# A change to a kernel

A Trainium2 kernel in Tile. Each change is traced through the code before it is run; then its result is given, and at the end why.

## The inputs

The reference program's inputs, by name, type and shape:

~~~text
x: float32 [4, 512, 512]
ctx_2048: float32 [4, 1024, 512]
mask_BxS2_bk0: bool [4, 1024]
g_xattn: float32 [2]
g_ffn: float32 [2]
L0_ffn_router_w: float32 [8, 512]
L0_ffn_wg: float32 [8, 512, 512]
L0_ffn_wu: float32 [8, 512, 512]
L0_ffn_wd: float32 [8, 512, 512]
L1_xattn_Wq: float32 [512, 512]
L1_xattn_bq: float32 [512]
L1_xattn_Wk: float32 [512, 512]
L1_xattn_bk: float32 [512]
L1_xattn_Wv: float32 [512, 512]
L1_xattn_bv: float32 [512]
L1_xattn_Wo: float32 [512, 512]
L1_xattn_bo: float32 [512]
L1_ffn_w1: float32 [8, 512, 2048]
L1_ffn_b1: float32 [8, 2048]
L1_ffn_w2: float32 [8, 2048, 512]
L1_ffn_b2: float32 [8, 512]
~~~

## The kernel

This version passes the check below. Parts that the changes do not touch are left out, as marked.

~~~python
from contextlib import ExitStack
import concourse.bass as bass
import concourse.tile as tile
from concourse import mybir
from concourse.masks import make_identity
from concourse._compat import with_exitstack
FP = mybir.dt.float32
BF = mybir.dt.bfloat16
F8 = mybir.dt.float8e4
U8 = mybir.dt.uint8
U32 = mybir.dt.uint32
AF = mybir.ActivationFunctionType
ALU = mybir.AluOpType
AX = mybir.AxisListType
PSUM = bass.MemoryType.PSUM
P = 128
MAGIC = 12582912.0
NEG = -1.0e30
LN_EPS = 1e-5
# ... lines 20 to 47 left out
):
    nc = tc.nc
    B, S, D = x.shape
    M = mem.shape[1]
    E = wgT.shape[0]
    F = w1.shape[2]
    NT = S // P
    NK = D // P
    NM = M // P
# ... lines 57 to 59 left out
    CAP = S // E
    HALF = 512
    def pool(stack, name, bufs=1, side=None, space=None):
# ... lines 63 to 68 left out
    const = pool(ctx, "const")
    xpool = pool(ctx, "xres")
    ident = const.tile([P, P], FP, tag="ident", name="ident")
    make_identity(nc, ident)
    ident_bf = const.tile([P, P], BF, tag="ident_bf", name="ident_bf")
    nc.vector.tensor_copy(ident_bf, ident)
    ones = const.tile([P, P], FP, tag="ones", name="ones")
    nc.gpsimd.memset(ones, 1.0)
    magic = const.tile([P, 1], FP, tag="magic", name="magic")
    nc.gpsimd.memset(magic, MAGIC)
    iota_e = const.tile([P, E], FP, tag="iota_e", name="iota_e")
    for e in range(E):
        nc.gpsimd.memset(iota_e[:, e : e + 1], float(e))
    xs = []
    for b in range(B):
        xt = xpool.tile([P, NT, D], FP, tag=f"x{b}", name=f"x{b}")
        xs.append(xt)
    gates = const.tile([P, 4], FP, tag="gates", name="gates")
    graw = const.tile([P, 4], FP, tag="graw", name="graw")
    nc.gpsimd.dma_start(out=graw[:, 0:2], in_=g_xattn.to_broadcast([P, 2]))
    nc.gpsimd.dma_start(out=graw[:, 2:4], in_=g_ffn.to_broadcast([P, 2]))
    gate_x0, gate_x1 = gates[:, 0:1], gates[:, 1:2]
    gate_f0, gate_f1 = gates[:, 2:3], gates[:, 3:4]
    rT = const.tile([P, NK, E], FP, tag="rT", name="rT")
    nc.gpsimd.dma_start(out=rT, in_=routerT.rearrange("(k p) e -> p k e", p=P))
    bq_t = const.tile([P, NK], FP, tag="bq", name="bq_t")
    nc.gpsimd.dma_start(out=bq_t, in_=bq)
    bk_t = const.tile([P, NK], FP, tag="bk", name="bk_t")
    nc.gpsimd.dma_start(out=bk_t, in_=bk)
    bv_t = const.tile([P, NK], FP, tag="bv", name="bv_t")
    nc.gpsimd.dma_start(out=bv_t, in_=bv)
    bo_t = const.tile([P, D], FP, tag="bo", name="bo_t")
# ... lines 101 to 106 stand in the diff
        if j == 0:
            mv_of[b] = stat.tile([P, NT, 2], FP, tag="mv", name=f"mv_{tag}_{b}", bufs=6)
# ... lines 109 to 137 stand in the diff
            nc.vector.tensor_copy(dst, src)
        else:
            nc.scalar.copy(dst, src)
    ET = mybir.EngineType
    NQ = B * NT
    NS = NQ + E - 1
    RW = 2 * D + 4
    ROOM = NQ * P
    sort_stack = ctx.enter_context(ExitStack())
    sortp = pool(sort_stack, "sort", side="right")
    sst = pool(sort_stack, "sort_stat", bufs=3, side="right")
    tern_d = tc.dram_tile([E * P, 3 * NK * D], U8, name="tern_d")
    rows_d = tc.dram_tile([E * ROOM, RW], U8, name="rows_d")
    y_d = tc.dram_tile([NS * P, D], FP, name="y_d")
    wmean = sortp.tile([P, 3, E], FP, tag="wmean", name="wmean")
    oh_all = sortp.tile([P, NQ, E], BF, tag="oh_all", name="oh_all")
    rank_all = sortp.tile([P, NQ], FP, tag="rank_all", name="rank_all")
    ws_all = sortp.tile([P, 2, NS], FP, tag="ws_all", name="ws_all")
    widx = sortp.tile([P, NS], U32, tag="widx", name="widx")
    ridx = sortp.tile([P, NS], U32, tag="ridx", name="ridx")
    pos = const.tile([P, NQ], U32, tag="pos", name="pos")
    earlier = sortp.tile([P, P], BF, tag="earlier", name="earlier")
    nc.gpsimd.memset(earlier, 1.0)
    nc.gpsimd.affine_select(
        out=earlier, in_=earlier, compare_op=ALU.is_gt, fill=0.0, base=0,
        pattern=[[1, P]], channel_multiplier=-1,
    )
    ones_b = sortp.tile([P, P], BF, tag="ones_b", name="ones_b")
    nc.gpsimd.memset(ones_b, 1.0)
    room_e = sortp.tile([P, E], FP, tag="room_e", name="room_e")
    for e in range(E):
        nc.gpsimd.memset(room_e[:, e : e + 1], float(e * ROOM))
    lane = sortp.tile([P, 1], FP, tag="lane", name="lane")
    nc.gpsimd.iota(
# ... lines 172 to 192 stand in the diff
    def add_row(b, j, eng):
        xt = xs[b][:, j, :]
        eng.tensor_tensor(xt, xt, back_of.pop((b, j)), ALU.add)
    late_stack = ctx.enter_context(ExitStack())
    memc = pool(late_stack, "memc")
    w3p = pool(late_stack, "w3")
    mem_stack = ctx.enter_context(ExitStack())
    memp = pool(mem_stack, "mem", bufs=2)
    w3_all = w3p.tile([P, 4, NK * D], FP, tag="w3", name="w3_all")
    def ln_tile(n, tag):
        b, j = place_of(n)
        bn = sst.tile([P, 6], FP, tag="bn", name=f"bn_{tag}_{n}")
        nc.vector.bn_stats(bn, xs[b][:, j, :])
        mv = sst.tile([P, 2], FP, tag="mv1", name=f"mv_{tag}_{n}")
        nc.vector.bn_aggr(mv, bn)
        ve = sst.tile([P, 1], FP, tag="ve1", name=f"ve_{tag}_{n}")
        nc.vector.tensor_scalar(ve, mv[:, 1:2], LN_EPS, None, ALU.add)
        lv = sst.tile([P, 1], FP, tag="lv1", name=f"lv_{tag}_{n}")
        nc.scalar.activation(lv, mv[:, 1:2], AF.Ln, bias=eps_t)
        r0 = sst.tile([P, 1], FP, tag="r01", name=f"r0_{tag}_{n}")
        nc.scalar.activation(r0, lv, AF.Exp, scale=-0.5)
        q0 = sst.tile([P, 1], FP, tag="q01", name=f"q0_{tag}_{n}")
        nc.vector.tensor_scalar(q0, r0, r0, ve, ALU.mult, ALU.mult)
        q1 = sst.tile([P, 1], FP, tag="q11", name=f"q1_{tag}_{n}")
        nc.vector.tensor_scalar(q1, q0, -0.5, 1.5, ALU.mult, ALU.add)
        rstd = sst.tile([P, 1], FP, tag=f"rs1{tag}", name=f"rstd_{tag}_{n}", bufs=4)
        nc.vector.tensor_scalar(rstd, q1, r0, None, ALU.mult)
        return mv, rstd
    def normalise_tile(dst, n, mv, rstd):
        b, j = place_of(n)
        nc.vector.tensor_scalar(
            dst, xs[b][:, j, :], mv[:, 0:1], rstd, ALU.subtract, ALU.mult
        )
    with ExitStack() as st:
        rawp = pool(st, "raw")
        wk = pool(st, "a_work", bufs=2)
        ps_s = pool(st, "a_ps_s", bufs=1, space=PSUM)
        ps_p = pool(st, "a_ps_p", bufs=2, space=PSUM)
        ps_1 = pool(st, "a_ps_1", bufs=1, space=PSUM)
# ... lines 232 to 235 left out
        mem_of, raw_of, asum_of, xn_of, xnT_of, pr_of, prT_of, s_of = (
            {}, {}, {}, {}, {}, {}, {}, {}
        )
        oh_sum = None
# ... lines 240 to 259 left out
            t = memp.tile([P, NK, M], FP, tag="memT", name=f"memT_{b}", bufs=1)
            m = memp.tile([P, NM, D], FP, tag="mem", name=f"mem_{b}")
# ... lines 262 to 277 left out
            t = memp.tile([P, NM, D], FP, tag="mem", name=f"mem_{b}")
            nc.sync.dma_start(out=t, in_=mem[b].rearrange("(c p) d -> p c d", p=P))
            mem_of[p][1] = t
        def set_mask(p):
            mk8 = mem_of[p][2]
            bias = wk.tile([P, M], FP, tag="mbias", name=f"mbias_{p}")
# ... lines 284 to 291 left out
        def weight_load(q, eng=nc.sync):
# ... lines 293 to 332 left out
        def prepare(n):
            mv, rstd = ln_tile(n, "a")
            xn = wk.tile([P, D], FP, tag="xn", name=f"a_xn_{n}")
            normalise_tile(xn, n, mv, rstd)
            xn_of[n] = xn
        def turn_x(n):
            xn = xn_of.pop(n)
            tp = ps_1.tile([P, NK, P], FP, tag="tpx", name=f"a_tp_{n}")
            for k in range(NK):
                nc.tensor.transpose(tp[:, k, :], xn[:, bass.ts(k, P)], ident)
            xnT = wk.tile([P, NK, P], FP, tag="xnT", name=f"a_xnT_{n}")
            nc.scalar.copy(xnT, tp)
            xnT_of[n] = xnT
        def scores(n):
            xnT, memT_t = xnT_of.pop(n), mem_of[n // NT][0]
            s_ps = ps_s.tile([P, M], FP, tag="s", name=f"a_s_{n}")
            for h in range(M // HALF):
                for k in range(NK):
                    nc.tensor.matmul(
                        s_ps[:, bass.ts(h, HALF)], lhsT=xnT[:, k, :],
                        rhs=memT_t[:, k, bass.ts(h, HALF)],
# ... lines 354 to 356 left out
        def softmax(n):
            bias = mem_of[n // NT][3]
            pr = wk.tile([P, M], FP, tag="pr", name=f"a_pr_{n}")
            mx = sst.tile([P, 1], FP, tag="mx", name=f"a_mx_{n}")
            nc.vector.tensor_tensor_reduce(
                out=pr, in0=s_of.pop(n), in1=bias, scale=scale0, scalar=-3.0e38,
                op0=ALU.add, op1=ALU.max, accum_out=mx,
            )
            nmx = sst.tile([P, 1], FP, tag="nmx", name=f"a_nmx_{n}")
            nc.vector.tensor_scalar(nmx, mx, -1.0, None, ALU.mult)
            rs = sst.tile([P, 1], FP, tag="rs", name=f"a_rs_{n}")
            nc.scalar.activation(pr, pr, AF.Exp, bias=nmx, accum_out=rs)
            pr_of[n] = pr, rs
        def turn_p(n):
            pr = pr_of[n][0]
            prT = wk.tile([P, NM, P], FP, tag="prT", name=f"a_prT_{n}")
            for h in range(NM // 4):
                tp = ps_p.tile([P, 4, P], FP, tag="tp", name=f"a_tp2_{n}_{h}")
                for c in range(4):
# ... lines 376 to 382 stand in the diff
                nc.tensor.matmul(
# ... lines 384 to 389 stand in the diff
            rr = sst.tile([P, 1], FP, tag="rr", name=f"a_rr_{n}")
            nc.vector.reciprocal(rr, pr_of.pop(n)[1])
            co = sst.tile([P, 1], FP, tag="co", name=f"a_co_{n}")
            nc.vector.tensor_tensor(co, rr, mem_of[n // NT][4], ALU.mult)
# ... lines 394 to 401 stand in the diff
                    start=(k == 0), stop=(k == NK - 1),
                )
        route_of = {}
        def route_1(n):
            mv, rstd = ln_tile(n, "b")
            xn = wk.tile([P, D], FP, tag="bxn", name=f"b_xn_{n}")
            normalise_tile(xn, n, mv, rstd)
            am = sst.tile([P, 1], FP, tag="am", name=f"b_am_{n}")
            nc.vector.tensor_reduce(am, xn, AX.X, ALU.max, apply_absolute_value=True)
            route_of[n] = xn, am
        def route_2(n):
            xn, am = route_of[n]
            tp = ps_1.tile([P, NK, P], FP, tag="tpx", name=f"b_tp_{n}")
            for k in range(NK):
                nc.tensor.transpose(tp[:, k, :], xn[:, bass.ts(k, P)], ident)
            xnT = wk.tile([P, NK, P], FP, tag="bxnT", name=f"b_xnT_{n}", bufs=1)
            nc.scalar.copy(xnT, tp)
            amc = sst.tile([P, 1], FP, tag="amc", name=f"b_amc_{n}")
            nc.vector.tensor_scalar(amc, am, Q_EPS, None, ALU.max)
            ra = sst.tile([P, 1], FP, tag="ra", name=f"b_ra_{n}")
            nc.vector.reciprocal(ra, amc)
            sx = sst.tile([P, 1], FP, tag="sx", name=f"b_sx_{n}")
            nc.vector.tensor_scalar(sx, ra, 127.0, None, ALU.mult)
            row = wk.tile([P, RW], U8, tag="row", name=f"b_row_{n}", bufs=3)
            nc.vector.tensor_scalar(xn, xn, sx, MAGIC, ALU.mult, ALU.add)
            nc.vector.tensor_scalar(
                row[:, 0 : 2 * D].bitcast(BF), xn, -MAGIC, 127.0, ALU.add, ALU.min
            )
            rx = sst.tile([P, 1], FP, tag="rx", name=f"b_rx_{n}")
            nc.gpsimd.tensor_scalar(rx, amc, 1.0 / 127.0, None, ALU.mult)
            nc.gpsimd.tensor_scalar(
                row[:, 2 * D : RW].bitcast(FP), rx, rx, rx, ALU.mult, ALU.mult
            )
            route_of[n] = xnT, row
        def route_3(n):
            xnT, row = route_of[n]
            lg_ps = ps_1.tile([P, 512], FP, tag="lg", name=f"b_lgp_{n}")
            for k in range(NK):
                nc.tensor.matmul(
                    lg_ps[:, 0:E], lhsT=xnT[:, k, :], rhs=rT[:, k, :],
                    start=(k == 0), stop=(k == NK - 1),
                )
            lg = sst.tile([P, E], FP, tag="lg", name=f"b_lg_{n}")
            nc.vector.tensor_copy(lg, lg_ps[:, 0:E])
            m8 = sst.tile([P, 8], FP, tag="m8", name=f"b_m8_{n}")
            nc.vector.max(m8, lg)
            i8 = sst.tile([P, 8], U32, tag="i8", name=f"b_i8_{n}")
            nc.vector.max_index(i8, m8, lg)
            idx = sst.tile([P, 1], FP, tag="idx", name=f"b_idx_{n}")
            nc.vector.tensor_copy(idx, i8[:, 0:1])
            nc.vector.tensor_scalar(oh_all[:, n, :], iota_e, idx, None, ALU.is_equal)
        def route_4(n):
            nonlocal oh_sum
            oh = oh_all[:, n, :]
            rk_ps = ps_1.tile([P, 512], FP, tag="lg", name=f"b_rkp_{n}")
            nc.tensor.matmul(
                rk_ps[:, 0:E], lhsT=earlier, rhs=oh, start=True, stop=(n == 0)
            )
            if n:
# ... lines 461 to 472 stand in the diff
            place = sst.tile([P, E], FP, tag="place", name=f"b_place_{n}")
            nc.vector.tensor_tensor(place, room_e, oh, ALU.mult)
            plc = sst.tile([P, 1], FP, tag="plc", name=f"b_plc_{n}")
            nc.vector.tensor_reduce(plc, place, AX.X, ALU.add)
            to = sst.tile([P, 1], U32, tag="to", name=f"b_to_{n}")
            nc.vector.tensor_tensor(to, plc, rank_all[:, n : n + 1], ALU.add)
            row = route_of.pop(n)[1]
            nc.gpsimd.indirect_dma_start(
                out=rows_d[:, :], out_offset=bass.IndirectOffsetOnAxis(ap=to[:, :], axis=0),
                in_=row[:, :], in_offset=None,
            )
# ... lines 484 to 494 left out
        load_first()
        nc.scalar.activation(gates, graw, AF.Tanh)
        nc.scalar.preload_act_table_set("natural_log_exp_and_others")
        prepare(0)
# ... lines 499 to 505 stand in the diff
                some_weights(h)
                h += 1
            if 0 <= n - 1 < NQ:
                route_1(n - 1)
            if 0 <= n + 1 < NQ:
                scores(n + 1)
            if n + 2 < NQ:
# ... lines 513 to 516 left out
            if 0 <= n + 1 < NQ:
                softmax(n + 1)
            if n + 3 < NQ:
                prepare(n + 3)
            if n >= 0 and n % 4 != 3:
                some_weights(h)
# ... lines 523 to 546 stand in the diff
                load_mem((n + 5) // NT)
            if n >= 0 and (n + 4) % NT == 0 and n + 4 < NQ:
# ... lines 549 to 554 stand in the diff
        wk = pool(st, "b_work", bufs=2)
        wt_p = pool(st, "b_wt", bufs=3)
        ps_1 = pool(st, "b_ps_1", bufs=1, space=PSUM)
        ps_g = pool(st, "b_ps_g", bufs=2, space=PSUM)
        st.enter_context(
            tc.manual_schedule(engines={ET.PE, ET.Activation, ET.DVE, ET.Pool, ET.SP})
        )
        def small(shape, tag, dt=FP):
# ... lines 563 to 578 stand in the diff
                    ps, lhsT=memT_of[0][:, k, bass.ts(c, P)], rhs=wv_t[:, k, :],
# ... lines 580 to 628 stand in the diff
            per_tile(ends[:, 0 : E - 1]), ALU.is_ge,
# ... lines 630 to 657 stand in the diff
        )
        def fetch(i):
            row = wk.tile([P, RW], U8, tag="row", name=f"b_row_{i}", bufs=4)
            nc.gpsimd.indirect_dma_start(
                out=row[:, :], out_offset=None, in_=rows_d[:, :],
                in_offset=bass.IndirectOffsetOnAxis(ap=ridx[:, i : i + 1], axis=0),
            )
            row_of[i] = row
        def fetch_w(i):
            wt = wt_p.tile([P, 3 * NK * D], U8, tag="wt", name=f"b_wt_{i}", bufs=6)
            nc.gpsimd.indirect_dma_start(
                out=wt[:, :], out_offset=None, in_=tern_d[:, :],
                in_offset=bass.IndirectOffsetOnAxis(ap=widx[:, i : i + 1], axis=0),
            )
            wt_of[i] = wt.bitcast(F8).rearrange("p (k c f) -> p k c f", k=3, c=NK)
        def turn(src, tag, i, copy):
            tp = ps_1.tile([P, NK, P], BF, tag=f"t{tag[0]}", name=f"b_tp_{tag}_{i}")
            for k in range(NK):
                nc.tensor.transpose(tp[:, k, :], src[:, bass.ts(k, P)], ident_bf)
            dst = wk.tile([P, NK, P], BF, tag=tag, name=f"b_{tag}_{i}")
            copy(dst, tp)
            return dst
        def up(i):
            xT, w = xT_of.pop(i), wt_of[i]
            gu = []
            for m in range(2):
                ps = ps_g.tile([P, D], FP, tag=f"g{m}", name=f"b_g{m}_{i}")
# ... lines 685 to 702 left out
        def gate(i):
            r = h_of[i]
            h = wk.tile([P, D], FP, tag="h", name=f"b_h_{i}", bufs=3)
            nc.vector.tensor_tensor(h, gu_of.pop(i)[1], r, ALU.mult)
            hm = sst.tile([P, 1], FP, tag="hm", name=f"b_hm_{i}")
            nc.vector.tensor_reduce(hm, h, AX.X, ALU.max, apply_absolute_value=True)
            c1 = c_of.pop(i)
            hc = sst.tile([P, 1], FP, tag="hc", name=f"b_hc_{i}")
            nc.vector.tensor_scalar(hc, hm, c1, Q_EPS, ALU.mult, ALU.max)
            rh = sst.tile([P, 1], FP, tag="rh", name=f"b_rh_{i}")
            nc.vector.reciprocal(rh, hc)
            kh = sst.tile([P, 1], FP, tag="kh", name=f"b_kh_{i}", bufs=4)
            nc.vector.tensor_scalar(kh, rh, 127.0, c1, ALU.mult, ALU.mult)
            cg = sst.tile([P, 1], FP, tag="cg", name=f"b_cg_{i}", bufs=6)
            nc.gpsimd.tensor_tensor(cg, hc, ws_all[:, 1, i : i + 1], ALU.mult)
            h_of[i], cg_of[i] = (h, kh), cg
        def whole_1(i):
            h, kh = h_of[i]
            nc.scalar.activation(h, h, AF.Identity, bias=magic, scale=kh)
        def whole_2(i):
            h, _ = h_of.pop(i)
            hi = wk.tile([P, D], BF, tag="hi", name=f"b_hi_{i}", bufs=3)
            nc.vector.tensor_scalar(hi, h, -MAGIC, 127.0, ALU.add, ALU.min)
            hi_of[i] = hi
        def down(i, hT):
            y_ps = ps_g.tile([P, D], FP, tag="y", name=f"b_y_{i}")
            w = wt_of.pop(i)
# ... lines 730 to 732 left out
                    start=(k == 0), stop=(k == NK - 1),
                )
            y_of[i] = y_ps
        def store_y(i):
# ... lines 737 to 745 stand in the diff
        mine = small([P, NQ, E], "mine")
        nc.vector.tensor_tensor(
            mine, oh_all, off.unsqueeze(1).to_broadcast([P, NQ, E]), ALU.mult
        )
        posf = small([P, NQ], "posf")
        nc.vector.tensor_reduce(posf, mine, AX.X, ALU.add)
        nc.vector.tensor_tensor(pos, posf, rank_all, ALU.add)
        for i in range(-1, NS + 4):
            if 3 <= i + 3 < NS:
                fetch(i + 3)
                fetch_w(i + 3)
            hT = None
            if 0 <= i - 3 < NS:
                hT = turn(hi_of.pop(i - 3), "hT", i - 3, nc.vector.tensor_copy)
            if 0 <= i - 4 < NS:
                store_y(i - 4)
            if 0 <= i - 2 < NS:
                whole_1(i - 2)
                whole_2(i - 2)
            if 0 <= i < NS:
                up(i)
                scales(i)
                square(i)
            if i + 1 < NS:
# ... lines 770 to 789 stand in the diff
        wk = pool(st, "c_work", bufs=2)
# ... lines 791 to 796 stand in the diff
        )
        NG = B * NK
# ... lines 799 to 804 stand in the diff
        for i in range(2):
            t = big.tile([P, NT, 4, HD], BF, tag=f"pc{i}", name=f"c_pc_{i}")
            nc.gpsimd.memset(t, 0.0)
            pieces.append(t)
        kT_of = {g: kT_all[:, g % NK, :] for g in range(NG)}
        qT_of, oT_of = {}, {}
        mxn_of, mT_of, e_of, acc_of, ou_of, rec_of = {}, {}, {}, {}, {}, {}
        stats_of, xn_of, xnT_of = {}, {}, {}
        o_bank = ps_o.tile([P, S], FP, tag="o", name="c_o")
        def load_memory(b):
# ... lines 815 to 828 stand in the diff
            for k in range(NK):
                nc.tensor.transpose(tp[:, k, :], xn[:, bass.ts(k, P)], ident)
            for i in range(2):
                evacuate(i, xnT_of[b][i][:, :, bass.ts(j, P)], tp[:, 2 * i : 2 * i + 2, :])
        def project_q(b):
            xnT = xnT_of.pop(b)
            for o in range(NK):
                ps = ps_s.tile([P, 512], FP, tag="s", name=f"c_q_{b}_{o}")
# ... lines 837 to 841 left out
                qT = big.tile([P, S], FP, tag="qT", name=f"c_qT_{b}_{o}", bufs=6)
# ... lines 843 to 846 left out
        def project_k(g, n):
            b, o = divmod(g, NK)
            ps = ps_s.tile([P, 512], FP, tag="s", name=f"c_k_{g}_{n}")
            for k in range(NK):
                nc.tensor.matmul(
                    ps, lhsT=wk_t[:, k, bass.ts(o, P)],
                    rhs=memT_of[b][:, k, bass.ts(n, HALF)],
                    start=(k == 0), stop=(k == NK - 1),
                )
            nc.scalar.activation(
                kT_of[g][:, bass.ts(n, HALF)], ps, AF.Identity, bias=bk_t[:, o : o + 1]
            )
        def project_v(b, c):
            ps = ps_s.tile([P, 512], FP, tag="s", name=f"c_vp_{b}_{c}")
            for k in range(NK):
                nc.tensor.matmul(
                    ps, lhsT=memT_of[b][:, k, bass.ts(c, P)], rhs=wv_t[:, k, :],
                    start=(k == 0), stop=(k == NK - 1),
                )
            nc.scalar.copy(v_all[:, c, :], ps)
# ... lines 867 to 874 left out
                y = wk.tile([P, D], FP, tag="xn", name=f"c_y_{b}_{j}")
# ... lines 876 to 879 left out
        def score_pairs(t):
# ... lines 881 to 886 left out
            if u < NG * U:
                gs, ks = divmod(u, U)
# ... lines 889 to 957 left out
        def add_chunks(t):
# ... lines 959 to 962 left out
            eng = nc.vector if last_odd(t) else nc.gpsimd
# ... lines 964 to 984 left out
        def divide(g, q):
            rq = rec_of[g][:, bass.ts(q, P)]
            nc.vector.reciprocal(rq, rq)
            if q == NT - 1:
                oT = big.tile([P, S], FP, tag="oT", name=f"c_oT_{g}", bufs=5)
                nc.gpsimd.tensor_tensor(oT, ou_of.pop(g), rec_of[g], ALU.mult)
# ... lines 991 to 993 left out
        def reuse_memory():
            t = memc.tile([P, 2, NK, D], FP, tag="memT", name="c_wo_d_w", bufs=1)
# ... lines 996 to 999 left out
            xt = w3p.tile([P, NK, B, S], FP, tag="w3", name="d_xnT")
            return t[:, 0], t[:, 1], xt
        def normal_d(b, j, mean, rstd):
            xn = wk.tile([P, D], FP, tag="xn", name=f"d_xn_{b}_{j}")
            nc.vector.tensor_scalar(
                xn, xs[b][:, j, :], mean, rstd, ALU.subtract, ALU.mult
            )
            return xn
        def turn_d(pool_, tag, b, j, xn, eng):
            tp = pool_.tile([P, NK, P], FP, tag=tag, name=f"d_tp_{b}_{j}")
            for k in range(NK):
                nc.tensor.transpose(tp[:, k, :], xn[:, bass.ts(k, P)], ident)
            if eng is None:
                return tp
            leave_d(tp, b, j, eng)
        def leave_d(tp, b, j, eng):
            dst = d_xnT[:, :, b, bass.ts(j, P)]
            if eng is nc.scalar:
# ... lines 1018 to 1031 stand in the diff
                nc.tensor.matmul(
                    ps, lhsT=oT_of[NG - NK + o][:, bass.ts(j, P)], rhs=wo_last[:, o, :],
                    start=(o == 0), stop=False,
                )
            out_of[j] = ps
        def out_end(j):
# ... lines 1038 to 1041 left out
            xt = xs[B - 1][:, j, :]
            nc.vector.scalar_tensor_tensor(
                xt, out_of.pop(j), gate_x1, xt, ALU.mult, ALU.add
            )
        def divide_last(j, ps):
            q = bass.ts(j, P)
            g = NG - 1
            if j == 0:
                oT_of[g] = big.tile([P, S], FP, tag="oT", name=f"c_oT_{g}", bufs=5)
            rq = rec_of[g][:, q]
# ... lines 1052 to 1075 stand in the diff
                if d % (NK * U) == 0 and 1 <= d // (NK * U) < B:
                    b = d // (NK * U)
                    normalise_q(b, j)
                d = t + LEAD + NT - j
                if d % (NK * U) == 0 and 1 <= d // (NK * U) < B:
# ... lines 1081 to 1089 left out
            if 2 <= d < 14:
                leave_d(
                    tp_of.pop(d - 2), *divmod(d - 2, NT), (nc.vector, nc.scalar)[d % 2]
                )
            if 0 <= d < 12:
                b, j = divmod(d, NT)
                mean, rstd = stats_of[b]
                xn_of[b, j] = normal_d(b, j, mean[:, j : j + 1], rstd[:, j : j + 1])
            if t >= -AHEAD:
                score_pairs(t)
            if t in early:
                early[t]()
            d = t + 50
# ... lines 1103 to 1109 stand in the diff
                    ln_part(b, k // 4 - 1, "c")
                if k == 18:
                    stats_of[b] = ln_stats(b, "c", nc.gpsimd)
            if 0 <= t < NG * U and not last_odd(t):
                add_chunks(t)
# ... lines 1115 to 1120 left out
            if 0 <= t - LAG < NG * U:
                g, k = divmod(t - LAG, U)
                if k == 0 and g % NK == 0 and g:
                    for c in range(NM):
                        project_v(g // NK, c)
                weigh(g, k // 2, k % 2)
            d = t - T0 - 1
            if 0 <= d < 12:
                b, j = divmod(d, NT)
                tp_of[d] = turn_d(ps_s, "s", b, j, xn_of.pop((b, j)), None)
# ... lines 1131 to 1159 left out
        ps = sum_chunks(NG - 1, 1)
# ... lines 1161 to 1164 left out
        xn = normal_d(B - 1, 0, *ln_last(0))
# ... lines 1166 to 1174 left out
    with ExitStack() as st:
        wp = pool(st, "d_w", bufs=8)
        wk = pool(st, "d_work", bufs=2)
# ... lines 1178 to 1183 left out
        for j in range(1, NT):
            xn = normal_d(B - 1, j, *ln_last(j))
            turn_d(ps_t, "tp", B - 1, j, xn, (nc.vector, nc.scalar)[j % 2])
        for e in range(E):
# ... lines 1188 to 1219 left out
            r0 = (e * CAP) % P
            j = (e * CAP) // P
            for half in range(B * CAP // P):
# ... lines 1223 to 1230 left out
                for i in range(P // CAP):
# ... lines 1232 to 1237 left out
                    if r0 + CAP == P:
                        eng = nc.sync if e == E - 1 else nc.gpsimd
                        eng.dma_start(out=out[b, bass.ts(j, P), :], in_=xs[b][:, j, :])
def kernel(**inputs):
# ... lines 1242 to 1245 left out
    E, _, F = a["L1_ffn_w1"].shape
# ... lines 1247 to 1281 left out
~~~

## The check

Each version is built for the chip and then run in the instruction-level simulator with its race detector on. The run must end, and the outputs must be finite and agree with the reference within bounds. A version can fail by a data race, a semaphore race, a deadlock, NaN or inf, wrong values, a read of memory that it has not written, or a refusal by the build. The simulator fills memory that was never written with NaN and refuses most reads of bytes that still belong to an earlier tile. Tile gives a tile its slot at its first write; tiles of one tag take their slots in the order in which the code first writes them, while other ready work may be reordered; a deadlock over slots is found when the kernel is built.

## Change 1, to the kernel above

~~~diff
--- before.py
+++ after.py
@@ -101,6 +101,8 @@
     nc.gpsimd.dma_start(out=bo_t, in_=bo.to_broadcast([P, D]))
     b1_t = const.tile([P, E, NF], FP, tag="b1", name="b1_t")
     nc.gpsimd.dma_start(out=b1_t, in_=b1)
+    eps_c = const.tile([P, 1], FP, tag="eps_c", name="eps_c")
+    nc.gpsimd.memset(eps_c, LN_EPS)
     stat = pool(ctx, "stat", bufs=3)
     mv_of = {}
     def ln_part(b, j, tag):
@@ -109,29 +111,35 @@
         bn = stat.tile([P, 6], FP, tag="bn", name=f"bn_{tag}_{b}_{j}")
         nc.vector.bn_stats(bn, xs[b][:, j, :])
         nc.vector.bn_aggr(mv_of[b][:, j, :], bn)
-    def rsqrt(ve, w, tag, eng):
+    def tables(var, w, tag):
         lv = stat.tile([P, w], FP, tag=f"lv{w}", name=f"lv_{tag}")
-        nc.scalar.activation(lv, ve, AF.Ln)
+        nc.scalar.activation(lv, var, AF.Ln, bias=eps_c)
         r0 = stat.tile([P, w], FP, tag=f"r0{w}", name=f"r0_{tag}")
         nc.scalar.activation(r0, lv, AF.Exp, scale=-0.5)
-        q0 = stat.tile([P, w], FP, tag=f"q0{w}", name=f"q0_{tag}")
-        eng.tensor_tensor(q0, r0, r0, ALU.mult)
+        return r0
+    def newton(var, r0, w, tag, eng):
+        ve = stat.tile([P, w], FP, tag=f"ve{w}", name=f"ve_{tag}")
+        eng.tensor_scalar(ve, var, LN_EPS, None, ALU.add)
         q1 = stat.tile([P, w], FP, tag=f"q1{w}", name=f"q1_{tag}")
-        eng.tensor_tensor(q1, q0, ve, ALU.mult)
         q2 = stat.tile([P, w], FP, tag=f"q2{w}", name=f"q2_{tag}")
+        rstd = stat.tile([P, w], FP, tag=f"rstd{w}", name=f"rstd_{tag}", bufs=6)
+        if w == 1:
+            eng.tensor_scalar(q1, r0, r0, ve, ALU.mult, ALU.mult)
+        else:
+            q0 = stat.tile([P, w], FP, tag=f"q0{w}", name=f"q0_{tag}")
+            eng.tensor_tensor(q0, r0, r0, ALU.mult)
+            eng.tensor_tensor(q1, q0, ve, ALU.mult)
         eng.tensor_scalar(q2, q1, -0.5, 1.5, ALU.mult, ALU.add)
-        rstd = stat.tile([P, w], FP, tag=f"rstd{w}", name=f"rstd_{tag}", bufs=6)
         eng.tensor_tensor(rstd, q2, r0, ALU.mult)
         return rstd
+    def rsqrt(var, w, tag, eng):
+        return newton(var, tables(var, w, tag), w, tag, eng)
     def ln_stats(b, tag, eng):
         mv = mv_of.pop(b)
-        ve = stat.tile([P, NT], FP, tag="ve", name=f"ve_{tag}_{b}")
-        eng.tensor_scalar(ve, mv[:, :, 1], LN_EPS, None, ALU.add)
-        return mv[:, :, 0], rsqrt(ve, NT, f"{tag}_{b}", eng)
+        return mv[:, :, 0], rsqrt(mv[:, :, 1], NT, f"{tag}_{b}", eng)
     def normalise(dst, b, j, mean, rstd):
         nc.vector.tensor_scalar(
-            dst, xs[b][:, j, :], mean[:, j : j + 1], rstd[:, j : j + 1],
-            ALU.subtract, ALU.mult,
+            dst, xs[b][:, j, :], mean, rstd, ALU.subtract, ALU.mult
         )
     def evacuate(i, dst, src):
         if i % 2:
@@ -172,21 +180,30 @@
         lane, pattern=[[0, 1]], base=0, channel_multiplier=1,
         allow_small_or_imprecise_dtypes=True,
     )
+    cnt = sortp.tile([P, E], FP, tag="cnt", name="cnt")
     first = sortp.tile([P, NS], FP, tag="first", name="first")
     nc.gpsimd.iota(
         first, pattern=[[P, NS]], base=0, channel_multiplier=0,
         allow_small_or_imprecise_dtypes=True,
     )
+    first_lane = sortp.tile([P, NS], FP, tag="first_lane", name="first_lane")
+    nc.gpsimd.iota(
+        first_lane, pattern=[[P, NS]], base=0, channel_multiplier=1,
+        allow_small_or_imprecise_dtypes=True,
+    )
+    upto = sortp.tile([P, E, E], FP, tag="upto", name="upto")
+    nc.gpsimd.memset(upto, 0.0)
+    for e in range(E):
+        nc.gpsimd.memset(upto[:, e, 0 : e + 1], 1.0)
     eps_t = sortp.tile([P, 1], FP, tag="eps", name="eps_t")
     nc.gpsimd.memset(eps_t, LN_EPS)
     def place_of(n):
         return (n // NT + 1) % B, n % NT
     back_of = {}
-    def fetch_row(p, tag, b, j, bufs):
+    def fetch_row(back, b, j):
         t = ((b - 1) % B) * NT + j
-        back = p.tile([P, D], FP, tag=tag, name=f"b_back_{b}_{j}", bufs=bufs)
         nc.gpsimd.indirect_dma_start(
-            out=back[:, :], out_offset=None, in_=y_d[:, :],
+            out=back, out_offset=None, in_=y_d[:, :],
             in_offset=bass.IndirectOffsetOnAxis(ap=pos[:, t : t + 1], axis=0),
         )
         back_of[b, j] = back
@@ -376,7 +393,7 @@
                     nc.tensor.transpose(tp[:, c, :], pr[:, bass.ts(h * 4 + c, P)], ident)
                 nc.scalar.copy(prT[:, bass.ts(h, 4), :], tp)
             prT_of[n] = prT
-        def readout(n):
+        def readout(n, between=None):
             prT, mem_t = prT_of.pop(n), mem_of[n // NT][1]
             o_ps = ps_1.tile([P, D], FP, tag="o", name=f"a_o_{n}")
             for c in range(NM):
@@ -384,6 +401,8 @@
                     o_ps, lhsT=prT[:, c, :], rhs=mem_t[:, c, :],
                     start=(c == 0), stop=(c == NM - 1),
                 )
+                if c == NM // 2 and between is not None:
+                    between()
             return o_ps
         def finish(n, o_ps):
             b, j = place_of(n)
@@ -394,8 +413,8 @@
             nc.vector.scalar_tensor_tensor(
                 xs[b][:, j, :], o_ps, co, xs[b][:, j, :], ALU.mult, ALU.add
             )
-        def early_keys(ps, h):
-            for k in range(NK):
+        def early_keys(ps, h, ks=range(NK)):
+            for k in ks:
                 nc.tensor.matmul(
                     ps[:, bass.ts(h, HALF)], lhsT=proj["k"][:, k, 0:P],
                     rhs=mem_of[B - 1][0][:, k, bass.ts(h, HALF)],
@@ -461,12 +480,18 @@
                 nc.tensor.matmul(
                     rk_ps[:, 0:E], lhsT=ones_b, rhs=oh_sum, start=False, stop=True
                 )
-            total = sst.tile([P, E], BF, tag="oh_sum", name=f"b_ohsum_{n}")
-            if n:
-                nc.gpsimd.tensor_tensor(total, oh_sum, oh, ALU.add)
+            if n == NQ - 1:
+                cnt_ps = rk_ps[:, E : 2 * E]
+                nc.tensor.matmul(cnt_ps, lhsT=ones_b, rhs=oh_sum, start=True, stop=False)
+                nc.tensor.matmul(cnt_ps, lhsT=ones_b, rhs=oh, start=False, stop=True)
+                nc.vector.tensor_copy(cnt, cnt_ps)
             else:
-                nc.gpsimd.tensor_copy(total, oh)
-            oh_sum = total
+                total = sst.tile([P, E], BF, tag="oh_sum", name=f"b_ohsum_{n}")
+                if n:
+                    nc.gpsimd.tensor_tensor(total, oh_sum, oh, ALU.add)
+                else:
+                    nc.gpsimd.tensor_copy(total, oh)
+                oh_sum = total
             mine = sst.tile([P, E], FP, tag="mine", name=f"b_mine_{n}")
             nc.vector.tensor_tensor(mine, rk_ps[:, 0:E], oh, ALU.mult)
             nc.vector.tensor_reduce(rank_all[:, n : n + 1], mine, AX.X, ALU.add)
@@ -499,7 +524,7 @@
         set_mask(0)
         set_valid(0)
         h = 0
-        for n in range(-2, NQ + 2):
+        for n in range(-2, NQ):
             if 0 <= n < NQ:
                 turn_p(n)
             if n >= 0:
@@ -523,24 +548,14 @@
                 h += 1
             if 0 <= n - 2 < NQ:
                 route_3(n - 2)
+            if n == NQ - 1:
+                break
             if 0 <= n < NQ:
                 finish(n, readout(n))
-            if n == NQ:
-                early_keys(k0_ps, 1)
-                kT_all = memp.tile([P, NK, M], FP, tag="mem", name="c_kT")
-                v_all = memp.tile([P, NM, D], FP, tag="memT", name="c_v", bufs=1)
-                acc_all = memp.tile([P, 4, 2, S], FP, tag="mem", name="c_acc")
             if 0 <= n - 1 < NQ:
                 route_2(n - 1)
-            if n == NQ:
-                nc.scalar.activation(
-                    kT_all[:, 0, :], k0_ps, AF.Identity, bias=bk_t[:, 0:1]
-                )
             if 0 <= n - 2 < NQ:
                 route_4(n - 2)
-            if n == NQ - 1:
-                k0_ps = ps_s.tile([P, M], FP, tag="s", name="c_k_0")
-                early_keys(k0_ps, 0)
             if n >= -1 and (n + 5) % NT == 0 and n + 5 < NQ:
                 load_x((n + 5) // NT)
                 load_memT((n + 5) // NT)
@@ -549,6 +564,23 @@
                 set_mask((n + 4) // NT)
             if n >= 0 and (n + 3) % NT == 0 and n + 3 < NQ:
                 set_valid((n + 3) // NT)
+        n = NQ - 1
+        route_2(n - 1)
+        route_4(n - 2)
+        finish(n, readout(n, lambda: route_3(n - 1)))
+        route_1(n)
+        k0_ps = ps_s.tile([P, M], FP, tag="s", name="c_k_0")
+        early_keys(k0_ps, 0)
+        route_2(n)
+        route_4(n - 1)
+        early_keys(k0_ps, 1, range(0, 2))
+        route_3(n)
+        early_keys(k0_ps, 1, range(2, NK))
+        route_4(n)
+        kT_all = memp.tile([P, NK, M], FP, tag="mem", name="c_kT")
+        v_all = memp.tile([P, NM, D], FP, tag="memT", name="c_v", bufs=1)
+        acc_all = memp.tile([P, 4, 2, S], FP, tag="mem", name="c_acc")
+        nc.scalar.activation(kT_all[:, 0, :], k0_ps, AF.Identity, bias=bk_t[:, 0:1])
     wk_t, wv_t, wq_t, wo_t = (proj[k] for k in "kvqo")
     memT_of = {0: mem_of[B - 1][0]}
     with ExitStack() as st:
@@ -563,16 +595,17 @@
             return sortp.tile(shape, dt, tag=tag, name=f"b_{tag}")
         def per_tile(v):
             return v.unsqueeze(1).to_broadcast([P, NS, v.shape[-1]])
-        def keys_0(o, n, ps):
-            for k in range(NK):
+        def keys_0(o, n, ps, ks=range(NK)):
+            for k in ks:
                 nc.tensor.matmul(
                     ps, lhsT=wk_t[:, k, bass.ts(o, P)],
                     rhs=memT_of[0][:, k, bass.ts(n, HALF)],
                     start=(k == 0), stop=(k == NK - 1),
                 )
-            nc.scalar.activation(
-                kT_all[:, o, bass.ts(n, HALF)], ps, AF.Identity, bias=bk_t[:, o : o + 1]
-            )
+            if k == NK - 1:
+                nc.scalar.activation(
+                    kT_all[:, o, bass.ts(n, HALF)], ps, AF.Identity, bias=bk_t[:, o : o + 1]
+                )
         def values_0(c, ps):
             for k in range(NK):
                 nc.tensor.matmul(
@@ -580,49 +613,25 @@
                     start=(k == 0), stop=(k == NK - 1),
                 )
             nc.scalar.copy(v_all[:, c, :], ps)
-        def bias_0(ps):
-            bvx = wk.tile([P, NK, P], FP, tag="y", name="c_bvx", bufs=3)
-            nc.vector.tensor_copy(bvx, bv_t.unsqueeze(2).to_broadcast([P, NK, P]))
-            for k in range(NK):
-                nc.tensor.matmul(
-                    ps, lhsT=bvx[:, k, :], rhs=wo_t[:, k, :],
-                    start=(k == 0), stop=(k == NK - 1),
-                )
-            nc.vector.tensor_tensor(bo_t, bo_t, ps, ALU.add)
         def bank(tag, name):
             return ps_g.tile([P, D], FP, tag=tag, name=f"c_{name}")
-        cnt_ps = ps_1.tile([P, 512], FP, tag="tx", name="b_cnt")
-        nc.tensor.matmul(cnt_ps[:, 0:E], lhsT=ones_b, rhs=oh_sum, start=True, stop=True)
+        values_0(0, bank("y", "vp_0"))
         keys_0(1, 0, bank("g0", "k_1a"))
-        keys_0(1, 1, bank("g1", "k_1b"))
-        values_0(0, bank("y", "vp_0"))
-        wsc = small([P, 2, E], "wsc")
-        nc.gpsimd.tensor_tensor(wsc[:, 0], wmean[:, 0], wmean[:, 0], ALU.mult)
-        nc.gpsimd.tensor_tensor(wsc[:, 0], wsc[:, 0], wmean[:, 1], ALU.mult)
-        nc.gpsimd.tensor_scalar(
-            wsc[:, 1], wmean[:, 2], 1.0 / 127.0, gate_f0, ALU.mult, ALU.mult
+        k_1b = bank("g1", "k_1b")
+        keys_0(1, 1, k_1b, range(0, 2))
+        n2 = small([P, E], "n2")
+        nc.vector.tensor_scalar(n2, cnt, (P - 1.0) / 2, P * MAGIC, ALU.add, ALU.add)
+        room = small([P, E], "room")
+        nc.vector.tensor_scalar(room, n2, -P * MAGIC, None, ALU.add)
+        so_far = small([P, E, E], "so_far")
+        nc.vector.tensor_tensor(
+            so_far, upto, room.unsqueeze(1).to_broadcast([P, E, E]), ALU.mult
         )
-        cnt = small([P, E], "cnt")
-        nc.vector.tensor_copy(cnt, cnt_ps[:, 0:E])
-        n1 = small([P, E], "n1")
-        nc.vector.tensor_scalar(
-            n1, cnt, 1.0 / P, (P - 1.0) / P - 0.5 + 0.5 / P, ALU.mult, ALU.add
-        )
-        n2 = small([P, E], "n2")
-        nc.vector.tensor_scalar(n2, n1, MAGIC, None, ALU.add)
-        room = small([P, E], "room")
-        nc.vector.tensor_scalar(room, n2, -MAGIC, float(P), ALU.add, ALU.mult)
         ends = small([P, E], "ends")
-        nc.vector.tensor_copy(ends[:, 0:1], room[:, 0:1])
-        for e in range(1, E):
-            nc.vector.tensor_tensor(
-                ends[:, e : e + 1], ends[:, e - 1 : e], room[:, e : e + 1], ALU.add
-            )
+        nc.vector.tensor_reduce(ends, so_far, AX.X, ALU.add)
         used = small([P, E], "used")
-        nc.vector.tensor_scalar(used, cnt, 1.0, None, ALU.min)
-        nc.vector.tensor_tensor(used, used, iota_e, ALU.mult)
-        top = small([P, 1], "top")
-        nc.vector.tensor_reduce(top, used, AX.X, ALU.max)
+        nc.gpsimd.tensor_scalar(used, cnt, 1.0, None, ALU.min)
+        nc.gpsimd.tensor_tensor(used, used, iota_e, ALU.mult)
         over = small([P, NS, E - 1], "over")
         nc.vector.tensor_tensor(
             over, first.unsqueeze(2).to_broadcast([P, NS, E - 1]),
@@ -630,28 +639,29 @@
         )
         expert = small([P, NS], "expert")
         nc.vector.tensor_reduce(expert, over, AX.X, ALU.add)
+        top = small([P, 1], "top")
+        nc.vector.tensor_reduce(top, used, AX.X, ALU.max)
         nc.vector.tensor_scalar(expert, expert, top, None, ALU.min)
         nc.vector.tensor_scalar(widx, expert, float(P), lane, ALU.mult, ALU.add)
         ohs = small([P, NS, E], "ohs")
         nc.vector.tensor_tensor(
             ohs, per_tile(iota_e), expert.unsqueeze(2).to_broadcast([P, NS, E]), ALU.is_equal
         )
+        last = small([P, E], "last")
+        nc.gpsimd.tensor_tensor(last, room_e, cnt, ALU.add)
+        nc.gpsimd.tensor_scalar(last, last, -1.0, None, ALU.add)
         off = small([P, E], "off")
-        nc.vector.tensor_tensor(off, ends, room, ALU.subtract)
+        nc.gpsimd.tensor_tensor(off, ends, room, ALU.subtract)
+        base = small([P, E], "base")
+        nc.gpsimd.tensor_tensor(base, room_e, off, ALU.subtract)
         picked = small([P, NS, E], "picked")
-        base = small([P, E], "base")
-        nc.vector.tensor_tensor(base, room_e, off, ALU.subtract)
+        nc.vector.tensor_tensor(picked, ohs, per_tile(last), ALU.mult)
+        lim = small([P, NS], "lim")
+        nc.vector.tensor_reduce(lim, picked, AX.X, ALU.add)
         nc.vector.tensor_tensor(picked, ohs, per_tile(base), ALU.mult)
         row_i = small([P, NS], "row_i")
         nc.vector.tensor_reduce(row_i, picked, AX.X, ALU.add)
-        nc.vector.tensor_tensor(row_i, row_i, first, ALU.add)
-        nc.vector.tensor_scalar(row_i, row_i, lane, None, ALU.add)
-        last = small([P, E], "last")
-        nc.vector.tensor_tensor(last, room_e, cnt, ALU.add)
-        nc.vector.tensor_scalar(last, last, -1.0, None, ALU.add)
-        nc.vector.tensor_tensor(picked, ohs, per_tile(last), ALU.mult)
-        lim = small([P, NS], "lim")
-        nc.vector.tensor_reduce(lim, picked, AX.X, ALU.add)
+        nc.vector.tensor_tensor(row_i, row_i, first_lane, ALU.add)
         nc.vector.tensor_tensor(ridx, row_i, lim, ALU.min)
         wt_of, row_of, xT_of, gu_of, h_of, c_of, hi_of, cg_of, y_of = (
             {}, {}, {}, {}, {}, {}, {}, {}, {}
@@ -737,9 +747,18 @@
             y = wk.tile([P, D], FP, tag="y", name=f"b_ys_{i}", bufs=3)
             nc.scalar.activation(y, y_of.pop(i), AF.Copy, scale=cg_of.pop(i))
             nc.sync.dma_start(out=y_d[bass.ts(i, P), :], in_=y)
-        for i in range(3):
-            fetch(i)
-            fetch_w(i)
+        fetch_w(0)
+        fetch_w(1)
+        fetch(0)
+        fetch_w(2)
+        fetch(1)
+        fetch(2)
+        wsc = small([P, 2, E], "wsc")
+        nc.gpsimd.tensor_tensor(wsc[:, 0], wmean[:, 0], wmean[:, 0], ALU.mult)
+        nc.gpsimd.tensor_tensor(wsc[:, 0], wsc[:, 0], wmean[:, 1], ALU.mult)
+        nc.gpsimd.tensor_scalar(
+            wsc[:, 1], wmean[:, 2], 1.0 / 127.0, gate_f0, ALU.mult, ALU.mult
+        )
         for k in range(2):
             nc.vector.tensor_tensor(picked, ohs, per_tile(wsc[:, k]), ALU.mult)
             nc.vector.tensor_reduce(ws_all[:, k, :], picked, AX.X, ALU.add)
@@ -770,20 +789,15 @@
                 row = row_of[i + 1][:, 0 : 2 * D].bitcast(BF)
                 xT_of[i + 1] = turn(row, "xT", i + 1, nc.scalar.copy)
                 if i == -1:
-                    values_0(1, bank("y", "vp_1"))
+                    keys_0(1, 1, k_1b, range(2, NK))
             if hT is not None:
                 down(i - 3, hT)
             if 0 <= i < NS:
                 gate(i)
         keys_0(2, 0, bank("g0", "k_2a"))
         keys_0(2, 1, bank("g1", "k_2b"))
-        bias_0(bank("y", "bias"))
+        values_0(1, bank("y", "vp_1"))
         values_0(2, bank("g0", "vp_2"))
-        for j in range(NT):
-            fetch_row(wk, "y", 0, j, 3)
-        for j in range(NT):
-            add_row(0, j, nc.vector)
-            ln_part(0, j, "c")
     sort_stack.close()
     with ExitStack() as st:
         big = pool(st, "c_big")
@@ -791,6 +805,7 @@
         ps_s = ps_t = pool(st, "c_ps_r", bufs=7, space=PSUM)
         ps_o = pool(st, "c_ps_o", bufs=1, space=PSUM)
         scale1 = 1.0 / float(HD) ** 0.5
+        EB = 9
         ET = mybir.EngineType
         st.enter_context(
             tc.manual_schedule(engines={ET.PE, ET.Activation, ET.DVE, ET.Pool})
@@ -799,6 +814,10 @@
         U = 16
         AHEAD = 21
         LAG = 4
+        for j in range(NT):
+            if j % 2 == 0:
+                back2 = big.tile([P, 2, S], FP, tag="e", name=f"c_back_{j}", bufs=EB)
+            fetch_row(back2[:, j % 2, :], 0, j)
         ones_bf = big.tile([P, P], BF, tag="ones_bf", name="c_ones_bf")
         nc.gpsimd.memset(ones_bf, 1.0)
         pieces = []
@@ -815,14 +834,16 @@
             t = memc.tile([P, NK, M], FP, tag="memT", name=f"c_memT_{b}", bufs=1)
             nc.sync.dma_start(out=t, in_=memT[b].rearrange("(k p) m -> p k m", p=P))
             memT_of[b] = t
-        def normalise_q(b, j):
+        def normalise_q(b, j, mean=None, rstd=None):
             if j == 0:
                 xnT_of[b] = [
                     big.tile([P, 2, S], FP, tag="e", name=f"c_xnT_{b}_{i}", bufs=EB)
                     for i in range(2)
                 ]
             xn_of[b, j] = wk.tile([P, D], FP, tag="xn", name=f"c_xn_{b}_{j}")
-            normalise(xn_of[b, j], b, j, *stats_of[b])
+            if mean is None:
+                mean, rstd = (v[:, j : j + 1] for v in stats_of[b])
+            normalise(xn_of[b, j], b, j, mean, rstd)
         def turn_q(b, j):
             xn = xn_of.pop((b, j))
             tp = ps_s.tile([P, 4, P], FP, tag="s", name=f"c_tpx_{b}_{j}")
@@ -1018,14 +1039,18 @@
                 nc.scalar.copy(dst, tp)
             else:
                 nc.vector.tensor_copy(dst, tp)
+        def ln_row(b, j):
+            bn = stat.tile([P, 6], FP, tag="bn", name=f"bn_r_{b}_{j}")
+            nc.vector.bn_stats(bn, xs[b][:, j, :])
+            mv = stat.tile([P, 2], FP, tag="mv1", name=f"mv_r_{b}_{j}", bufs=4)
+            nc.vector.bn_aggr(mv, bn)
+            return mv, tables(mv[:, 1:2], 1, f"r_{b}_{j}")
         def ln_last(j):
             bn = stat.tile([P, 6], FP, tag="bn", name=f"bn_e_{j}")
             nc.vector.bn_stats(bn, xs[B - 1][:, j, :])
             mv = stat.tile([P, 2], FP, tag="mv1", name=f"mv_e_{j}", bufs=4)
             nc.vector.bn_aggr(mv, bn)
-            ve = stat.tile([P, 1], FP, tag="ve1", name=f"ve_e_{j}", bufs=4)
-            nc.vector.tensor_scalar(ve, mv[:, 1:2], LN_EPS, None, ALU.add)
-            return mv[:, 0:1], rsqrt(ve, 1, f"e_{j}", nc.vector)
+            return mv[:, 0:1], rsqrt(mv[:, 1:2], 1, f"e_{j}", nc.vector)
         def out_begin(j):
             ps = ps_s.tile([P, 512], FP, tag="s", name=f"c_out_{B - 1}_{j}")
             for o in range(NK - 1):
@@ -1052,24 +1077,42 @@
             nc.vector.tensor_tensor(rq, rq, ps[:, q], ALU.add)
             nc.vector.reciprocal(rq, rq)
             nc.vector.tensor_tensor(oT_of[g][:, q], ou_of[g][:, q], rq, ALU.mult)
-        EB = 9
         LEAD = AHEAD + 2
         early = {
             -19: lambda: project_v(0, 5), -16: lambda: project_v(0, 6),
             -13: lambda: project_v(0, 7),
             -9: lambda: project_k(3, 0), -6: lambda: project_k(3, 1),
         }
-        stats_of[0] = ln_stats(0, "c", nc.vector)
-        normalise_q(0, 0)
-        normalise_q(0, 1)
+        def row_0(j):
+            add_row(0, j, nc.vector)
+            stats_of[0, j] = ln_row(0, j)
+        def normal_0(j):
+            mv, r0 = stats_of.pop((0, j))
+            normalise_q(0, j, mv[:, 0:1], newton(mv[:, 1:2], r0, 1, f"c_{j}", nc.vector))
+        row_0(0)
+        row_0(1)
+        normal_0(0)
+        row_0(2)
+        normal_0(1)
         turn_q(0, 0)
-        normalise_q(0, 2)
+        row_0(3)
         project_v(0, 3)
         turn_q(0, 1)
-        normalise_q(0, 3)
+        normal_0(2)
+        normal_0(3)
+        project_v(0, 4)
         turn_q(0, 2)
-        project_v(0, 4)
         turn_q(0, 3)
+        bvx = big.tile([P, 2, S], FP, tag="e", name="c_bvx", bufs=EB)[:, 0, :].rearrange(
+            "p (k q) -> p k q", k=NK
+        )
+        nc.vector.tensor_copy(bvx, bv_t.unsqueeze(2).to_broadcast([P, NK, P]))
+        ps = ps_s.tile([P, 512], FP, tag="s", name="c_bias")
+        for k in range(NK):
+            nc.tensor.matmul(
+                ps, lhsT=bvx[:, k, :], rhs=wo_t[:, k, :], start=(k == 0), stop=(k == NK - 1)
+            )
+        nc.vector.tensor_tensor(bo_t, bo_t, ps, ALU.add)
         for t in range(-LEAD, NG * U + LAG):
             for j in range(NT):
                 d = t + LEAD + NT + 1 - j
@@ -1103,7 +1146,8 @@
             if d >= NK * U and d // (NK * U) < B:
                 b, k = divmod(d, NK * U)
                 if k < 16 and k % 4 == 0:
-                    fetch_row(wk, "xn", b, k // 4, 2)
+                    back = wk.tile([P, D], FP, tag="xn", name=f"b_back_{b}_{k}")
+                    fetch_row(back, b, k // 4)
                 if 3 <= k < 16 and k % 4 == 3:
                     add_row(b, k // 4, nc.gpsimd)
                 if 6 <= k < 20 and k % 4 == 2:
~~~

### Trace

1. Hunks in order.
 - `eps_c`: new const [P,1], Pool memset.
 - `rsqrt` is split into `tables` (ACT) and `newton`. Stat tags are `lv{w}`, `r0{w}`, `ve{w}`, `q0{w}`, `q1{w}`, `q2{w}`, `rstd{w}`; `normalise` takes [P,1] columns.
 - New sortp tiles `cnt`, `first_lane`, `upto`; `fetch_row` takes its destination.
 - `readout` gains `between`; `early_keys` gains `ks`.
 - `route_4` computes the count in `rk_ps[:, E:2E]` on the last n.
 - The phase a loop is cut at NQ-1 and its tail written out.
 - Phase b: split `keys_0`, no `bias_0`, new rounding for `room`, prefix sum through `upto`, several ops moved to Pool, fetches reordered, `values_0(1)` moved to the end.
 - Phase c: back rows and `bvx` in tag `e` (EB = 9), per-row statistics for batch 0, bias matmul here.

2. Statistics. `activation(lv, var, AF.Ln, bias=eps_c)` gives ln(var+eps), as `ln_tile` does with `eps_t`. For w=1, `tensor_scalar(q1, r0, r0, ve, mult, mult)` is r0²·ve, with two fp32 [P,1] scalars: legal. For w=NT, q0 and q1 are formed as before, with `ve` written inside `newton` first. `mv[:, :, 1]` is a strided SBUF input. `eps_c` is set by the memset before any reader. The printed callers of `normalise` and `rsqrt` (`normalise_q`, `ln_stats`, `ln_last`) all use the new signatures.

3. Could the count matmul damage the ranks? `cnt_ps = rk_ps[:, E : 2 * E]` shares the bank with the rank group. Its `start=True` clears written-bits over the whole 2 KiB bank, but per the Trainium skill's PSUM page only bits, not data, are cleared. The rank group has already ended with `lhsT=ones_b, rhs=oh_sum, start=False, stop=True`, so nothing accumulates onto columns 0..E-1 afterwards. The second count matmul finds bits set on E..2E-1 and adds. `mine` then reads intact ranks. Tile orders PE against the DVE reads within this tile. `oh_sum` holds the total through NQ-2, plus `oh`: the full count.

4. Tail of phase a, with B=4, NT=4, NQ=16. At n=14: finish(14), route_2(13), route_4(12). At n=15: turn_p(15), route_1(14), route_3(13), break. Tail: route_2(14), route_4(13), readout(15) with route_3(14) inside, route_1(15), route_2(15), route_4(14), route_3(15), route_4(15). Every stage of every n runs once and in order. `bxnT` has one slot: route_3(14) reads it before route_2(15) writes. `lg` has one PSUM slot: lg13, rk13, lg14, rk14, lg15, rk15, each drained before the next. `o_ps` stays open across route_3(14) in another tile, hence another bank, so its bits survive. The loads skipped by the break all require n+3, n+4 or n+5 below NQ, false at 15.

5. `some_weights` loses calls. Before, n = 0..17 gave 18 plus 14 calls with n%4 != 3, so 32; now 16 + 12 = 28. Could a weight go unconverted, leaving `tern_d` rows unwritten? The body of `some_weights` is left out. Three matrices for each of E experts would be 24 units at E=8, under 28, but the units per call are not printed. This stays open, without evidence of a fault.

6. `early_keys`: h=0 takes k 0..3; h=1 takes k 0,1 then 2,3, with route_3(15) in another bank between. Start is at k=0 and stop at NK-1. The activation reads `k0_ps` after both halves. `kT_all`, `v_all` and `acc_all` keep their tags and order.

7. Rounding: P·MAGIC = 1.5·2^30, where fp32 spacing is 128. cnt=0: 63.5 rounds to 0. cnt=1: 64.5 to 128. cnt=128: 191.5 to 128. cnt=129: 192.5 to 256. So `room` is the count rounded up to 128, and subtracting P·MAGIC is exact. `upto[:, e, 0:e+1]=1` makes `ends[e]` the sum of room[0..e], matching the removed running sum.

8. Phase b order. Pool runs `used`, then `last`, `off`, `base` after `ends`, then fetch_w(0). `widx` needs `top`, which needs `used`: DVE waits for Pool, and Pool waits only for `cnt`. `off` waits for `ends`, earlier on DVE. `picked` waits for `last`, and `ridx` for `base`; none of those Pool ops wait for later DVE work, so there is no cycle. `wsc` now follows the fetches on Pool, still before its readers in `ws_all`; `ridx` does not need it. `first_lane` = 128i + lane replaces the two adds exactly.

9. `k_1b`: k 0,1 go into a g1 slot; `if k == NK - 1` withholds the activation. At i=-1, after turn(0), k 2,3 finish it. up(0) takes g1's second slot at i=0, and up(1) takes the first after the activation. No transpose targets that bank. Tag y: vp_0, the y tiles, vp_1. Values 0, 1, 2 are made here and 3..7 in phase c: none missing.

10. Back rows. S equals D here, since `HALF`-wide tiles, `xt` and the `[P, NK, P]` rearrange agree at 512; `back2[:, j % 2, :]` is [P,512]. The gather depends on the `y_d` stores through a DRAM tile, and `pos` lives in const, surviving `sort_stack.close()`. `out=back` passes a tile object in the later caller; tiles are passed whole to DMAs elsewhere, as in `dma_start(out=rT, ...)`.

11. Slots of tag `e`: back 0, back 1, xnT 0, xnT 1, bvx make 5 of 9. Backs end with `add_row` for rows 1 and 3, bvx with the bias matmul, all before the score loop in program order. `EB` is now defined before its first use. No later tile must be produced to free these.

12. Batch 0 order: row 0, row 1, normal 0, row 2, normal 1, turn 0, row 3, project_v, turn 1, normal 2, normal 3. `r01` and `lv1` have 3 slots, with at most two live r0 values; `mv1` has 4. `xn` has 2: normal 2 follows turn 0, normal 3 follows turn 1. ACT waits for bn_aggr of row 3, which follows the evacuation of turn 0 on DVE and waits for no later ACT work: no circular wait. `stats_of[0, j]` replaces `stats_of[0]`; the `stats_of[b]` read at `0 <= d < 12` includes b=0, and with `out` having changed xs it needs fresh statistics, whose assignment is left out.

13. Bias: `bvx` is DVE-written before the matmuls; `bo_t` is updated before the score loop. `wo_t` still exists in `proj`. Added space is under a kilobyte per partition; the total cannot be formed.

14. Nothing printed fails. The riskiest new access is the count group in the rank bank, closed by the rank matmul's `stop=True` and data surviving a bit clear. Remaining risk lies in the 28 `some_weights` calls and unseen space. The forecast is a pass.

Verdict before the run: it passes the check (chance of passing: 82 in 100).

### Result

The version passed the check. It also gave the right result on a Trainium2 chip.

## Why change 1 passed

A near version deadlocked:

~~~text
DeadlockException: Deadlock detected!
Tile c_memT_1_5219 (needed by I-5220, InstDMACopy from kernel.py::835) is waiting for a slot of tag 'memT' of pool 'memc' (bufs=1); all of that tag's slots are held by memT_0_1503.
Tile b_cnt_2786 (needed by I-2787, InstMatmult from kernel.py::485) is waiting for a slot of tag 'lg' of pool 'a_ps_1' (bufs=1); all of that tag's slots are held by b_rkp_15_2783.
If the tiles on a line above must be live at the same time, raise bufs= for their tag or give some of them another tag.
  line 1322, in kernel: with tile.TileContext(nc) as tc:
~~~

From that version to this one:

~~~diff
--- before.py
+++ after.py
@@ -482,8 +482,8 @@
                 )
             if n == NQ - 1:
-                cnt_ps = ps_1.tile([P, 512], FP, tag="lg", name="b_cnt")
-                nc.tensor.matmul(cnt_ps[:, 0:E], lhsT=ones_b, rhs=oh_sum, start=True, stop=False)
-                nc.tensor.matmul(cnt_ps[:, 0:E], lhsT=ones_b, rhs=oh, start=False, stop=True)
-                nc.vector.tensor_copy(cnt, cnt_ps[:, 0:E])
+                cnt_ps = rk_ps[:, E : 2 * E]
+                nc.tensor.matmul(cnt_ps, lhsT=ones_b, rhs=oh_sum, start=True, stop=False)
+                nc.tensor.matmul(cnt_ps, lhsT=ones_b, rhs=oh, start=False, stop=True)
+                nc.vector.tensor_copy(cnt, cnt_ps)
             else:
                 total = sst.tile([P, E], BF, tag="oh_sum", name=f"b_ohsum_{n}")
~~~

The weak place is the expert count on the last token tile. It needs a PSUM destination while `rk_ps`, the only slot of tag "lg" in `ps_1` (bufs=1), is still live: `nc.vector.tensor_tensor(mine, rk_ps[:, 0:E], oh, ALU.mult)` reads it after the count's matmuls in the code. The near version asked for a second "lg" tile there. Its first write needs a slot that is freed only after `mine`, which phase a's `tc.manual_schedule` keeps on DVE behind the copy out of `cnt_ps`, and the build reported the wait: `b_cnt_2786` waits for a slot held by `b_rkp_15_2783`. The message's other line, `c_memT_1_5219` waiting on `memT_0_1503`, is likely just a later tile stuck behind the same stop.

Here `cnt_ps = rk_ps[:, E : 2 * E]` takes no new slot. Sharing the bank is sound because the rank group has already closed with `lhsT=ones_b, rhs=oh_sum, start=False, stop=True`, and the Trainium skill's PSUM page says a group's first matmul clears written-bits over the bank, not data. So columns 0 to E-1 keep the ranks for `mine`, and the second count matmul adds onto columns E to 2E-1. The slot rule comes from the message and the printed `bufs=1`; the bit rule from the skill page.

The trace in hindsight. The forecast was right. Step 3 decided the bank sharing and closed it soundly; it did not say that a separate "lg" tile would deadlock, though step 4 counted that tag's one slot. Steps 5 and 12 rest on left-out lines: the 28 `some_weights` calls and the later `stats_of[0]`. The pass settles both doubts, and the space doubt of step 13.

To carry over. When a change adds a matmul result beside a live tile of a one-slot PSUM tag, check whether that tile is still read later in the code; if columns of its bank are reused instead, check that its accumulation group has closed before the new group starts.
